# A change to a kernel

A Trainium2 kernel in raw Bass. Each change is traced through the code before it is run; then its result is given, and at the end why.

## The kernel

This version passes the check below. Parts that the changes do not touch are left out, as marked.

~~~python
from contextlib import ExitStack
import concourse.bass as bass
from concourse import mybir
F32 = mybir.dt.float32
F32R = mybir.dt.float32r
BF16 = mybir.dt.bfloat16
I32 = mybir.dt.int32
U8 = mybir.dt.uint8
ALU = mybir.AluOpType
ACT = mybir.ActivationFunctionType
AX = mybir.AxisListType.X
P = 128
def flamingo_gated_layer(nc, x, ctx_768, mask, g_xattn, g_ffn, ln_x_g, ln_x_b, ln_l_g, ln_l_b, qn_g, kn_g,
                         Wq, Wkv, Wlkv, Wo, bo, w_router, w1, b1, w2, b2, out):
    B, S, D = x.shape
    _, SC, DC = ctx_768.shape
    DH = qn_g.shape[0]
    H = Wq.shape[0] // DH
    NE = w_router.shape[1]
    HID = w1.shape[2]
    T = S // P
    NT = T + 1
    EC = D // P
    QK = 2 * H * DH
    HALF = S // 2
    HT = T // 2
    GROUPS_W = 6
    LATENT_GROUPS = 2 * EC
    GROUPS = LATENT_GROUPS + 2
    KT = NT
    NI = H * KT
    BLOCK = 32
    OUT_SLOTS = 3
    NP_RING = 3
    POOL_LO = (17, 19, 25, 27)
    AHEAD = 2
    EPS, RMS_EPS = 1e-5, 1e-8
    SCALE = float(DH) ** -0.5
    SAFE = 60.0
    TM = 256
    MH = TM // P
    NTOK = B * S
    REGION = NTOK + TM
    ROW = D + 2
    HC = HID // P
    NTILES = 2 * NTOK // TM + NE - 1
    routed = nc.dram_tensor("routed", (NE * REGION, ROW), F32).ap()
    total = nc.dram_tensor("total", (NTOK + TM, D), F32).ap()
    persistent = ExitStack()
    with persistent, nc.allow_non_contiguous_dma(reason="columns of parameters, a few bytes each"):
        pad_rows = persistent.enter_context(nc.sbuf_tensor("pad_rows", [P, MH, ROW], F32))
        pad_at = persistent.enter_context(nc.sbuf_tensor("pad_at", [P, NE], I32))
        tile_count = persistent.enter_context(nc.sbuf_tensor("tile_count", [P, 1], I32))
        tile_row = persistent.enter_context(nc.sbuf_tensor("tile_row", [P, NTILES], I32))
        tile_switch = persistent.enter_context(nc.sbuf_tensor("tile_switch", [P, NTILES], I32))
# ... lines 56 to 66 stand in the diff
        w2_hi, w2_lo = (flat(K1)[:, k * HC * D:(k + 1) * HC * D].rearrange("p (c d) -> p c d", c=HC) for k in range(2))
        w1_parts = [tuple(w[:, :, k * HID // 2:(k + 1) * HID // 2] for w in (w1_raw, w1_hi, w1_lo)) for k in range(2)]
        w2_parts = [tuple(w[:, k * HC // 2:(k + 1) * HC // 2, :] for w in (w2_raw, w2_hi, w2_lo)) for k in range(2)]
        with ExitStack() as ctx:
            def sb(name, shape, dt=F32):
                return ctx.enter_context(nc.sbuf_tensor(name, shape, dt))
            def sem(name):
                return ctx.enter_context(nc.semaphore(name))
# ... lines 75 to 90 left out
            qg_row = sb("qg_row", [P, DH])
            kg_row = sb("kg_row", [P, DH])
# ... lines 93 to 101 left out
            token_id = sb("token_id", [P, T])
            cr = sb("cr", [SC, DC])
            mask_u8 = sb("mask_u8", [SC, 1], U8)
            mask_bias = sb("mask_bias", [SC, 1])
            stats = sb("stats", [P, NT, 6])
            mv = sb("mv", [P, NT, 2])
            var_in = sb("var_in", [P, NT])
# ... lines 109 to 115 stand in the diff
            lc_lo = sb("lc_lo", [P, 2, P], F32R)
            big = sb("big", [P, 2 * T * ROW])
            qk_sb = sb("qk_sb", [P, 3, QK])
            sq = sb("sq", [P, 2, QK])
            ss = sb("ss", [P, 2, 8])
            ssm = sb("ssm", [P, 2, 8])
            rr = sb("rr", [P, 2, 8])
            qkd = sb("qkd", [P, 2, 2 * QK])
            K2 = sb("K2", [P, H // 2, S + P], F32R)
            V_hi = sb("V_hi", [P, KT, H // 2 * 3 * DH], F32R)
            V_lo = sb("V_lo", [P, KT, H // 2 * 3 * DH], F32R)
# ... lines 127 to 150 left out
            den_inv = sb("den_inv", [P, HALF // BLOCK])
# ... lines 152 to 159 left out
            row_f = sb("row_f", [P, NTILES])
# ... lines 161 to 163 left out
            p_f32 = [qk_sb[:, 0:2, :].rearrange("p t d -> p (t d)"), sq[:].rearrange("p t d -> p (t d)")]
            p_hi = [ln_hi[:, 1, :], p_ring_hi[:, 0, :], p_ring_hi[:, 1, :]]
            p_lo = [ln_lo[:, 1, :], p_ring_lo[:, 0, :], p_ring_lo[:, 1, :]]
            den = lnf[:].rearrange("p t d -> p (t d)")
# ... lines 168 to 173 left out
            rows = [big[:, k * T * ROW:(k + 1) * T * ROW].rearrange("p (t r) -> p t r", t=T) for k in range(2)]
            psS = [ctx.enter_context(nc.psum_tensor(f"psS{i}", [P, S], F32)) for i in range(2)]
            psO = [ctx.enter_context(nc.psum_tensor(f"psO{i}", [P, S], F32)) for i in range(2)]
# ... lines 177 to 186 left out
            seq_loaded = sem("seq_loaded")
# ... lines 188 to 192 left out
            xb_ready = sem("xb_ready")
# ... lines 194 to 199 left out
            proj_read = sem("proj_read")
# ... lines 201 to 211 left out
            p_ready_pool = sem("p_ready_pool")
            exp_done = sem("exp_done")
# ... lines 214 to 236 left out
            plan_ready = sem("plan_ready")
            slots_ready = sem("slots_ready")
            scattered = sem("scattered")
            dump_zeroed = sem("dump_zeroed")
            zero_ready = sem("zero_ready")
            raw_loaded = sem("raw_loaded")
# ... lines 243 to 248 stand in the diff
            NPOOL = 17
            ROUTE = 21
            block = ctx.enter_context(nc.Block())
            def load_sequence(sp, b):
                sp.dma_start(xr[:], x[bass.ds(b, 1)].rearrange("a (t p) d -> p (a t) d", p=P)).then_inc(seq_loaded, 16)
                sp.dma_start(cr[:], ctx_768[bass.ds(b, 1)].rearrange("a s d -> (a s) d")).then_inc(seq_loaded, 16)
                sp.dma_start(mask_u8[:], mask[bass.ds(b, 1)].rearrange("a s -> s a")).then_inc(seq_loaded, 16)
            def store_tokens(sp, b):
                sp.wait_ge(x2_ready, b * T + T)
                sp.dma_start(total[bass.ds(b * S, S)].rearrange("(t p) d -> p t d", p=P), xb[:]).then_inc(x2_stored, 16)
            def value_slots(V, t, p):
                return V[0:p, t, :].rearrange("p (i s d) -> p i s d", i=H // 2, s=3)[:, :, 0:3:2, :]
            def halves(odd):
                return (slice(DH, P), slice(0, DH)) if odd else (slice(0, DH), slice(DH, P))
            def turned_heads(t, keep):
                ps, n = psS[t % 2], P if t < T else SC
                pairs = lambda c: ps[keep, c:c + H // 2 * n].rearrange("p (h n) -> p h n", h=H // 2)
                return pairs(0), pairs(H // 2 * P), slice(t * P, t * P + n)
            def wait_probabilities(eng, b, i):
                before = sum(k < i for k in POOL_LO)
                if i in POOL_LO:
                    eng.wait_ge(p_ready_pool, b * len(POOL_LO) + (before + 1))
                else:
                    eng.wait_ge(p_ready, b * (NI - len(POOL_LO)) + (i - before + 1))
# ... lines 273 to 280 stand in the diff
                    eng.sem_inc(passed, 1)
                eng.tensor_scalar(rows[0][:, t, 0:D], xb[:, t, :], mv2[:, t, 0:1], rstd2[:, t:t + 1], ALU.subtract,
                                  ALU.mult).then_inc(y_ready, 1)
            def norm_group(g):
                if g >= LATENT_GROUPS:
                    c = g - LATENT_GROUPS
                    return lnf[:, g % 2, 0:SC], lc_hi[:, c, 0:SC], lc_lo[:, c, 0:SC]
                hb, c = divmod(g, EC)
                cols = slice(hb * HALF, (hb + 1) * HALF)
                return lnf[:, g % 2, :], ln_hi[:, c, cols], ln_lo[:, c, cols]
            def weight_groups():
                f = lambda o, n: o[:, n * HALF:(n + 1) * HALF]
# ... lines 293 to 297 left out
                yield f(psO[0], 0), wc_hi[:, 0, :], wc_lo[:, 0, :]
                yield f(psO[0], 1), wc_hi[:, 1, :], wc_lo[:, 1, :]
            def norm_psum(g):
                if g >= LATENT_GROUPS:
                    return psS[0][:, (g - LATENT_GROUPS) * HALF:(g - LATENT_GROUPS) * HALF + SC]
                hb, c = divmod(g, EC)
                return psS[hb][:, c * HALF:(c + 1) * HALF]
            def scores_psum(i):
                return psS[(i + 1) % 2]
            def out_psum(t):
                n = t % OUT_SLOTS
                return psO[n // 2][:, (n % 2) * HALF:(n % 2) * HALF + D]
            @block.sync
            def _(sp):
# ... lines 312 to 319 left out
                for dst, src in (
# ... lines 321 to 323 left out
                    (qg[0:DH, :], column(qn_g)), (qg[DH:P, :], column(qn_g)),
                    (kg[0:DH, :], column(kn_g)), (kg[DH:P, :], column(kn_g)),
                    (qg_row[:], wide(qn_g).to_broadcast([P, DH])), (kg_row[:], wide(kn_g).to_broadcast([P, DH])),
# ... lines 327 to 332 left out
                sp.dma_start(b1_raw[:], b1[0].rearrange("(c p) -> p c", p=P)).then_inc(raw_loaded, 16)
                sp.dma_start(b2_raw[:], b2[0:1].to_broadcast([P, D])).then_inc(raw_loaded, 16)
                sp.wait_ge(zero_ready, 1)
                sp.dma_start(total[NTOK:NTOK + TM].rearrange("(t p) d -> p t d", p=P),
                             pad_rows[:, :, 0:D]).then_inc(dump_zeroed, 16)
                with sp.Fori(0, B - 1) as b:
# ... lines 339 to 344 left out
                sp.wait_ge(xb_ready, B)
                sp.wait_ge(xn_ready, B * 3)
                sp.dma_start(w1_raw, w1[0].rearrange("(c p) h -> p c h", p=P)).then_inc(raw_loaded, 16)
                store_tokens(sp, B - 1)
                sp.wait_ge(logits_done, B)
                sp.dma_start(w2_raw, w2[0].rearrange("(c p) d -> p c d", p=P)).then_inc(raw_loaded, 16)
                sp.wait_ge(pads_known, 1)
                for e in range(NE):
# ... lines 353 to 358 stand in the diff
            @block.gpsimd
            def _(pool):
                for a, value in ((gx, 0.0), (bx, 0.0), (ident, 0.0), (tri, 1.0), (ones, 1.0), (minus_half, -0.5), (pad_rows, 0.0),
                                 (var_in, 1.0), (base, 0.0)):
                    pool.memset(a[:], value).then_inc(pool_const, 1)
                pool.wait_ge(pool_const, 4)
                pool.affine_select(out=ident[:], in_=ident[:], compare_op=ALU.not_equal, fill=1.0, base=0,
# ... lines 366 to 368 left out
                for a, value in ((wst_c[:, :, DC:2 * P], 0.0), (cn[:, DC:2 * P], 0.0), (lc_hi[:, :, SC:P], 0.0), (lc_lo[:, :, SC:P], 0.0),
                                 (K1[:, :, S + SC:S + P], 0.0), (K2[:, :, S + SC:S + P], 0.0), (V_hi[:], 1.0), (V_lo[:], 0.0)):
# ... lines 371 to 381 left out
                def head_roots(b, with_rows):
                    for t in range(NT):
                        n = 8 if t < T else H
                        p = P if t < T else SC
# ... lines 386 to 395 left out
                def scatter(b):
# ... lines 397 to 399 left out
                    for t in range(T):
                        for k in range(2):
                            pool.indirect_dma_start(routed, bass.IndirectOffsetOnAxis(ap=slot_i[:, k, t:t + 1], axis=0),
                                                    rows[k][:, t, :], None,
                                                    bounds_check=NE * REGION - 1).then_inc(scattered, 16)
# ... lines 405 to 416 left out
                cut_probabilities(0, POOL_LO[0:2])
                norm_root(1)
                cut_probabilities(0, POOL_LO[2:])
                with pool.Fori(1, B) as b:
# ... lines 421 to 427 left out
                    cut_probabilities(b, POOL_LO[0:2])
                    with pool.If(b < B - 1):
                        norm_root(b + 1)
                    cut_probabilities(b, POOL_LO[2:])
                    pool.wait_ge(scattered, b * (32 * T))
                    pool.sem_inc(passed, 1)
                second_root(B - 1)
                scatter(B - 1)
                pool.wait_ge(scattered, B * (32 * T))
            @block.scalar
            def _(act):
                for g, (src, dst, _) in enumerate(weight_groups()):
                    act.wait_ge(wT_done, g + 1)
                    act.activation(dst, src, ACT.Copy).then_inc(w_hi_ready, 1)
                act.wait_ge(consts_loaded, 16 * NCONST)
                act.activation(gate[:], gate_raw[:], ACT.Tanh).then_inc(gate_ready, 1)
                def front(b, with_router):
                    def norm_hi(g):
                        gain, bias = (gl, bl) if g < LATENT_GROUPS else (gx, bx)
                        c = g % EC if g < LATENT_GROUPS else g - LATENT_GROUPS
                        dst, hi, _ = norm_group(g)
# ... lines 449 to 454 left out
                        act.activation(hi, norm_psum(g), ACT.Identity, scale=gain[:, c:c + 1],
                                       bias=bias[:, c:c + 1]).then_inc(ln_hi_ready, 1)
                    def read_projection(t):
# ... lines 458 to 461 left out
                            act.wait_ge(ss_ready, b * NT + (t - 1))
                        o = psO[t % 2]
                        if t < T:
                            act.activation(qk_sb[:, t % 3, :], o[:, 0:QK], ACT.Copy)
                            act.activation(sq[:, t % 2, :], o[:, 0:QK], ACT.Square)
                            act.activation(value_slots(V_hi, t, P), o[:, QK:QK + H * DH].rearrange(
                                "p (i s d) -> p i s d", i=2, s=2), ACT.Copy).then_inc(proj_read, 1)
# ... lines 469 to 476 stand in the diff
                            keep, other = halves(odd)
                            q_src, k_src, cols = turned_heads(t, keep)
                            if t < T:
                                act.activation(Q1[keep, odd:H:2, cols], q_src, ACT.Copy, scale=gqk[keep, 0:1])
                            act.activation(K1[keep, odd:H:2, cols], k_src, ACT.Copy)
                            ins = act.activation(K1[other, odd:H:2, cols], k_src, ACT.Copy)
                        ins.then_inc(qk_hi_ready, 1)
# ... lines 484 to 497 left out
                def turned_rows(b):
                    for hb in range(2):
                        act.wait_ge(yT_done, b * 2 + (hb + 1))
                        act.activation(yT[:, :, hb * HALF:(hb + 1) * HALF],
                                       psO[1 - hb][:].rearrange("p (c n) -> p c n", c=EC), ACT.Copy).then_inc(yT_ready, 1)
# ... lines 503 to 505 left out
                def second_rows(b):
                    act.wait_ge(y_ready, b * T + T)
                    act.activation(rows[1][:, :, 0:D], rows[0][:, :, 0:D], ACT.Copy).then_inc(y2_ready, 1)
                def attention(b, with_router):
                    def attention_hi(c, n):
                        act.wait_ge(o_read, b * 2 * H + (4 * c + 3 + n))
                        cols = slice(n * HALF, (n + 1) * HALF)
                        act.activation(att_hi[:, c, cols], attf[:, c, cols], ACT.Copy).then_inc(att_hi_ready, 1)
                    act.wait_ge(mask_ready, b + 1)
                    for i in range(NI):
                        h, kt = divmod(i, KT)
                        p = P if kt < T else SC
                        bias = shift[:, 0:1] if kt < T else mask_bias[:, 0:1]
                        act.wait_ge(s_done, b * NI + (i + 1))
                        if i >= NP_RING:
                            act.wait_ge(av_done, b * NI + (i - NP_RING + 1))
                        act.activation(p_hi[i % NP_RING][0:p, :], scores_psum(i)[0:p, :], ACT.Exp, bias=bias).then_inc(p_hi_done, 1)
                        if i >= 2:
                            wait_probabilities(act, b, i - 2)
                        act.activation(p_f32[i % 2][0:p, :], scores_psum(i)[0:p, :], ACT.Exp, bias=bias).then_inc(exp_done, 1)
# ... lines 526 to 533 left out
                with act.Fori(1, B) as b:
                    front(b, True)
                    attention(b, True)
                turned_rows(B - 1)
                router_exp(B - 1)
                second_rows(B - 1)
                act.wait_ge(raw_loaded, 64)
                for raw, hi, _ in w1_parts + w2_parts:
                    act.activation(hi, raw, ACT.Copy).then_inc(first_hi_ready, 1)
            @block.vector
            def _(dve):
                def norm_stats(b, part):
                    if part == 0:
                        dve.wait_ge(seq_loaded, b * 48 + 48)
                        dve.bn_stats(stats[0:SC, T, :], cr[:])
                    for t in range(part * HT, part * HT + HT):
                        dve.bn_stats(stats[:, t, :], xr[:, t, :]).then_inc(stat_ready, 1)
                def norm_variance(b):
# ... lines 552 to 555 left out
                    dve.bn_aggr(mv[0:SC, T, :], stats[0:SC, T, :]).then_inc(mv_ready, 1)
                    dve.wait_ge(mv_ready, b + 1)
                    dve.tensor_scalar(var_in[:, 0:T], mv[:, 0:T, 1], 1.0 + EPS, EPS * EPS, ALU.mult, ALU.add)
                    dve.tensor_scalar(var_in[0:SC, T:NT], mv[0:SC, T, 1:2], EPS, None, ALU.add).then_inc(var_ready, 1)
                def norm_rows(b, part):
                    if part == 0:
                        dve.wait_ge(rstd_ready, b + 1)
                        dve.tensor_scalar(cn[:, 0:DC], cr[:], mv[0:SC, T, 0:1], rstd[0:SC, T:NT], ALU.subtract,
                                          ALU.mult).then_inc(xn_ready, 1)
                    for t in range(part * HT, part * HT + HT):
                        ins = dve.tensor_scalar(xn[:, t, :], xr[:, t, :], mv[:, t, 0:1], rstd[:, t:t + 1], ALU.subtract, ALU.mult)
                    ins.then_inc(xn_ready, 1)
                NORM_STEPS = (17, 18, 19, 25, 27)
                def norm_part(b, n):
                    if n < 2:
                        norm_stats(b, n)
                    elif n == 2:
                        norm_variance(b)
                    else:
                        norm_rows(b, n - 3)
                def mask_to_bias(b, first=False):
                    if not first:
                        dve.wait_ge(exp_done, b * NI)
# ... lines 579 to 581 left out
                    dve.tensor_tensor(mask_bias[:], mask_bias[:], shift[0:SC, :], ALU.min).then_inc(mask_ready, 1)
                def norm_lo(b, g):
                    dve.wait_ge(ln_hi_ready, b * GROUPS + (g + 1))
                    src, hi, lo = norm_group(g)
                    dve.tensor_tensor(lo, src, hi.bitcast(F32), ALU.subtract).then_inc(ln_ready, 1)
                def front(b, with_last):
                    def mean_squares(t):
                        p, n = (P, 8) if t < T else (SC, H)
                        dve.wait_ge(proj_read, b * NT + (t + 1))
                        if t >= 2:
                            dve.wait_ge(rr_ready, b * NT + (t - 1))
                        dve.tensor_reduce(ss[0:p, t % 2, 0:n], sq[0:p, t % 2, 0:n * DH].rearrange("p (h d) -> p h d", d=DH),
                                          AX, ALU.add).then_inc(ss_ready, 1)
                        dve.wait_ge(ss_ready, b * NT + (t + 1))
                        dve.tensor_scalar(ssm[0:p, t % 2, 0:n], ss[0:p, t % 2, 0:n], 1.0 / DH, RMS_EPS * RMS_EPS, ALU.mult,
                                          ALU.max).then_inc(ssm_ready, 1)
                        v0 = QK if t < T else H * DH
                        dve.tensor_tensor(value_slots(V_lo, t, p),
                                          psO[t % 2][0:p, v0:v0 + H * DH].rearrange("p (i s d) -> p i s d", i=H // 2, s=2),
                                          value_slots(V_hi, t, p).bitcast(F32), ALU.subtract).then_inc(v_ready, 1)
                    def scale_heads(t):
                        p, n = (P, 8) if t < T else (SC, H)
# ... lines 604 to 606 left out
                        ins = dve.tensor_tensor(
                            qkd[0:p, t % 2, 0:n * DH].rearrange("p (h d) -> p h d", d=DH),
                            qk_sb[0:p, t % 3, 0:n * DH].rearrange("p (h d) -> p h d", d=DH),
                            rr[0:p, t % 2, 0:n].unsqueeze(2).to_broadcast([p, n, DH]), ALU.mult)
                        ins.then_inc(qkd_ready, 1)
                    def heads_lo(t):
                        dve.wait_ge(qk_hi_ready, b * NT + (t + 1))
                        for odd in range(2):
                            keep, other = halves(odd)
                            q_src, k_src, cols = turned_heads(t, keep)
                            if t < T:
                                dve.scalar_tensor_tensor(
                                    out=Q1[other, odd:H:2, cols], in0=q_src, scalar=gqk[keep, 0:1],
                                    in1=Q1[keep, odd:H:2, cols].bitcast(F32), op0=ALU.mult, op1=ALU.subtract)
                            ins = dve.tensor_tensor(K2[keep, :, cols], k_src, K1[keep, odd:H:2, cols].bitcast(F32), ALU.subtract)
# ... lines 622 to 637 left out
                def attention(b, between):
                    def denominators(h, n):
                        v0 = 0 if h % 2 == 0 else DH
                        d0 = DH - v0
                        cols = slice(n * HALF, (n + 1) * HALF)
                        dve.wait_ge(av_done, b * NI + KT * (h + 1))
                        if h > 0:
                            dve.wait_ge(o_read, b * 2 * H + (2 * h + n - 1))
                        dve.transpose(den[d0:d0 + DH, cols], psO[h % 2][d0:d0 + DH, cols]).then_inc(den_step, 1)
                        dve.wait_ge(den_step, b * 4 * H + (4 * h + 2 * n + 1))
                        dve.reciprocal(den_inv[v0:v0 + DH, :], den[d0:d0 + DH, n * HALF:(n + 1) * HALF:BLOCK]).then_inc(den_step, 1)
                    def quotients(h, n):
                        v0 = 0 if h % 2 == 0 else DH
                        cols = slice(n * HALF, (n + 1) * HALF)
                        dve.wait_ge(den_step, b * 4 * H + (4 * h + 2 * n + 2))
                        dve.transpose(den[v0:v0 + DH, cols].rearrange("p (k j) -> p k j", j=BLOCK),
                                      den_inv[v0:v0 + DH, :].unsqueeze(2).to_broadcast([DH, HALF // BLOCK, BLOCK])).then_inc(den_ready, 1)
                        dve.wait_ge(den_ready, b * 2 * H + (2 * h + n + 1))
                        dve.tensor_tensor(attf[v0:v0 + DH, h // 2, cols], psO[h % 2][v0:v0 + DH, cols], den[v0:v0 + DH, cols],
                                          ALU.mult).then_inc(o_read, 1)
                    def attention_lo(c, n):
                        cols = slice(n * HALF, (n + 1) * HALF)
                        dve.wait_ge(att_hi_ready, b * 2 * EC + (2 * c + n + 1))
                        dve.tensor_tensor(att_lo[:, c, cols], attf[:, c, cols], att_hi[:, c, cols].bitcast(F32),
                                          ALU.subtract).then_inc(att_ready, 1)
                    for i in range(NI):
                        if i not in POOL_LO:
                            probabilities_lo(dve, b, i).then_inc(p_ready, 1)
                        h, kt = divmod(i, KT)
                        if h >= 1 and kt in (2, 4):
                            denominators(h - 1, kt // 2 - 1)
                        if h >= 1 and kt in (3, 5):
                            quotients(h - 1, kt // 2 - 1)
# ... lines 671 to 705 left out
                def router_logits(b):
                    then_step = stepper(b, 0)
                    dve.wait_ge(logits_done, b + 1)
                    then_step(dve.tensor_copy(lg[:], psO[1][:, 0:T * NE].rearrange("p (t e) -> p t e", t=T)))
                    then_step(dve.tensor_reduce(lmax[:], lg[:], AX, ALU.max))
                    then_step(dve.tensor_tensor(lz[:], lg[:], wide(lmax[:]), ALU.subtract))
# ... lines 712 to 738 left out
                def router_slots(b):
                    then_step = stepper(b, 18)
                    dve.wait_ge(rank_done, b + 1)
                    for t in range(T):
                        dve.tensor_tensor(base[:, t + 1, :], base[:, t, :], psO[1][:, HALF + t * NE:HALF + (t + 1) * NE],
                                          ALU.add).then_inc(base_ready, 1)
                        dve.wait_ge(base_ready, b * (T + 2) + (t + 1))
                    then_step(dve.tensor_tensor(slot[:], psO[1][:, 0:T * NE].rearrange("p (t e) -> p t e", t=T), base[:, 0:T, :], ALU.add))
# ... lines 747 to 769 left out
                dve.tensor_scalar(region0[:], iota_i[:, 0:8], float(REGION), None, ALU.mult).then_inc(dve_const, 1)
                for g, (src, hi, lo) in enumerate(weight_groups()):
                    dve.wait_ge(w_hi_ready, g + 1)
                    dve.tensor_tensor(lo, src, hi.bitcast(F32), ALU.subtract).then_inc(w_ready, 1)
# ... lines 774 to 784 left out
                dve.tensor_scalar(shift[:], shift[:], -SCALE * DH, SAFE, ALU.mult, ALU.add).then_inc(dve_const, 1)
# ... lines 786 to 790 left out
                dve.tensor_scalar(pad_rows[:, :, D:D + 1].rearrange("p m a -> p (m a)"), iota_i[:, 8:8 + MH],
# ... lines 792 to 796 left out
                def next_norm(i):
                    if i in NORM_STEPS:
                        norm_part(1, NORM_STEPS.index(i))
                attention(0, next_norm)
                with dve.Fori(1, B) as b:
# ... lines 802 to 809 left out
                    def router_and_norm(i):
# ... lines 811 to 820 left out
                        if i in NORM_STEPS:
                            with dve.If(b < B - 1):
                                norm_part(b + 1, NORM_STEPS.index(i))
                    attention(b, router_and_norm)
                for t in range(T):
                    residual(B - 1, t)
                    second_stats(B - 1, t)
                second_variance(B - 1)
                for t in range(T):
                    normed_row(dve, B - 1, t)
                router_steps(B - 1)
# ... lines 832 to 840 left out
                then_plan(dve.tensor_scalar(tiles_i[:], count, float(TM - 1), None, ALU.add))
                then_plan(dve.tensor_scalar(tiles_i[:], tiles_i[:], TM.bit_length() - 1, None, ALU.arith_shift_right))
                then_plan(dve.tensor_scalar(tiles[:], tiles_i[:], 1.0, None, ALU.max))
                dve.tensor_scalar(jump[:], tiles[:], -float(TM), float(REGION), ALU.mult, ALU.add)
                then_plan(dve.tensor_copy(ends[:, 0:1], tiles[:, 0:1]))
                for e in range(1, NE):
                    then_plan(dve.tensor_tensor(ends[:, e:e + 1], ends[:, e - 1:e], tiles[:, e:e + 1], ALU.add))
                then_plan(dve.tensor_tensor(begun[:], wide_e(tile_id[:]), wide_t(ends[:]), ALU.is_ge))
                then_plan(dve.tensor_tensor(jumped[:], begun[:], wide_t(jump[:]), ALU.mult))
# ... lines 850 to 856 stand in the diff
                then_plan(dve.tensor_reduce(last_f[:], begun[:, :, 0:NE - 1], AX, ALU.add))
                dve.tensor_copy(tile_count[:], ends[:, NE - 1:NE])
                then_plan(dve.scalar_tensor_tensor(out=tile_switch[:], in0=expert_f[:], scalar=1.0, in1=last_f[:], op0=ALU.add,
                                                   op1=ALU.mult))
                for k, (raw, hi, lo) in enumerate(w1_parts + w2_parts):
                    dve.wait_ge(first_hi_ready, k + 1)
                    dve.tensor_tensor(lo, raw, hi.bitcast(F32), ALU.subtract).then_inc(first_cut, 1)
            @block.tensor
            def _(pe):
# ... lines 866 to 870 left out
                turned = [(psS[0], c * HALF + j * P, rows_qk[j][:, c * P:(c + 1) * P], c) for c in range(EC) for j in range(4)]
                turned += [(psS[1], c * D + j * P, rows_v[j][:, c * P:(c + 1) * P], 2) for c in range(EC) for j in range(2)]
                turned += [(psS[1], HALF + c * D + j * P, wst_o[:, j, c * P:(c + 1) * P], 3) for c in range(EC) for j in range(2)]
                turned += [(psO[0], c * HALF + j * P, wst_c[:, j, c * P:(c + 1) * P], 4 + c) for c in range(2) for j in range(4)]
                for n, (ps, col, src, g) in enumerate(turned):
                    ins = pe.transpose(ps[:, col:col + P], src, ident[:])
# ... lines 877 to 879 left out
                def passes(o, parts):
                    for n, (l, r) in enumerate(parts):
                        ins = pe.matmul(o, l, r, start=(n == 0), stop=(n == len(parts) - 1))
                    return ins
                def turn_latents(b, first=False):
# ... lines 885 to 887 left out
                    for hb in range(2):
                        pe.wait_ge(xn_ready, b * 3 + (hb + 2))
                        for c in range(EC):
                            for t in range(HT):
                                ins = pe.transpose(psS[hb][:, c * HALF + t * P:c * HALF + (t + 1) * P],
                                                   xn[:, hb * HT + t, c * P:(c + 1) * P], ident[:])
                            ins.then_inc(xT_done, 1)
                def front(b, with_router):
                    def turn_context():
# ... lines 897 to 900 left out
                        for c in range(2):
                            pe.transpose(psS[0][:, c * HALF:c * HALF + SC], cn[:, c * P:(c + 1) * P], ident[0:SC, 0:SC]).then_inc(xT_done, 1)
                    def project(t):
# ... lines 904 to 909 left out
                        o = psO[t % 2]
                        if t < T:
                            cols = slice(t * P, (t + 1) * P)
                            pairs = lambda f: [p for c in range(EC) for p in (
                                (ln_hi[:, c, cols], w_hi[:, c, f]), (ln_hi[:, c, cols], w_lo[:, c, f]),
                                (ln_lo[:, c, cols], w_hi[:, c, f]))]
                            passes(o[:, 0:QK], pairs(slice(0, QK)))
                            passes(o[:, QK:QK + H * DH], pairs(slice(QK, QK + H * DH))).then_inc(proj_done, 1)
                        else:
                            passes(o[:, 0:2 * H * DH], [p for c in range(2) for p in (
                                (lc_hi[:, c, :], wc_hi[:, c, :]), (lc_hi[:, c, :], wc_lo[:, c, :]),
                                (lc_lo[:, c, :], wc_hi[:, c, :]))]).then_inc(proj_done, 1)
                    def turn_heads(t):
# ... lines 923 to 929 left out
                        p, n = (P, H) if t < T else (SC, H // 2)
                        for j in range(n):
                            col = j * P if t < T else H // 2 * P + j * SC
                            ins = pe.transpose(psS[t % 2][:, col:col + p], qkd[0:p, t % 2, j * P:(j + 1) * P], ident[0:p, 0:p])
# ... lines 934 to 943 left out
                def turn_rows(b, hb):
                    pe.wait_ge(y_ready, b * T + HT * (hb + 1))
                    for c in range(EC):
                        for t in range(HT):
                            ins = pe.transpose(psO[1 - hb][:, c * HALF + t * P:c * HALF + (t + 1) * P],
                                               rows[0][:, hb * HT + t, c * P:(c + 1) * P], ident[:])
                    ins.then_inc(yT_done, 1)
                def logits(b):
                    for t in range(T):
                        if t % HT == 0:
                            pe.wait_ge(yT_ready, b * 2 + (t // HT + 1))
                        ins = passes(psO[1][:, t * NE:(t + 1) * NE], [(yT[:, c, t * P:(t + 1) * P], router[:, c, :]) for c in range(EC)])
                    ins.then_inc(logits_done, 1)
                def ranks(b):
                    pe.wait_ge(chosen_ready, b + 1)
                    pe.matmul(psO[1][:, 0:T * NE], tri[:], chosen[:], start=True, stop=True)
                    pe.matmul(psO[1][:, HALF:HALF + T * NE], ones[:], chosen[:], start=True, stop=True).then_inc(rank_done, 1)
                def attention(b, with_router):
                    def scores(i):
                        h, kt = divmod(i, KT)
# ... lines 964 to 967 left out
                        keys = slice(kt * P, (kt + 1) * P)
                        for n in range(2):
                            pe.matmul(scores_psum(i)[:, n * HALF:(n + 1) * HALF], K1[:, h, keys], Q1[:, h, n * HALF:(n + 1) * HALF],
                                      start=True, stop=False)
                        rows_hi = slice(0, DH) if h % 2 == 0 else slice(DH, P)
                        for n in range(2):
                            ins = pe.matmul(scores_psum(i)[:, n * HALF:(n + 1) * HALF], K2[rows_hi, h // 2, keys],
                                            Q1[rows_hi, h, n * HALF:(n + 1) * HALF], start=False, stop=True)
                        ins.then_inc(s_done, 1)
                    def values(i):
                        h, kt = divmod(i, KT)
                        wait_probabilities(pe, b, i)
                        if kt == 0 and h >= 2:
# ... lines 981 to 993 stand in the diff
                            scores(i)
                        if with_router and i == 1:
                            logits(b - 1)
                        if with_router and i == 8:
                            ranks(b - 1)
                        if with_router and i == KT + AHEAD:
# ... lines 1000 to 1003 left out
                def project_out(b):
                    for t in range(T):
# ... lines 1006 to 1009 left out
                        cols = slice(t * P, (t + 1) * P)
                        passes(out_psum(t), [p for c in range(EC) for p in (
                            (att_hi[:, c, cols], wo_hi[:, c, :]), (att_hi[:, c, cols], wo_lo[:, c, :]),
                            (att_lo[:, c, cols], wo_hi[:, c, :]))]).then_inc(o_done, 1)
# ... lines 1014 to 1016 left out
                with pe.Fori(1, B) as b:
                    turn_latents(b)
                    project_out(b - 1)
                    front(b, True)
                    attention(b, True)
                project_out(B - 1)
                for hb in range(2):
                    pe.wait_ge(x2_ready, B * T)
                    turn_rows(B - 1, hb)
# ... lines 1026 to 1034 stand in the diff
    TM = MH * P
    REGION = routed.shape[0] // NE
    NTOK = REGION - TM
    NQ = HC // 2
    tile_count, tile_row, tile_switch = plan
    b1_raw, b2_raw, w1_raw, w2_raw = raw
    w1_parts, w2_parts = parts
    (w1_hi, w1_lo), (w2_hi, w2_lo) = cut_weights
    NTILES = tile_row.shape[1]
    with ExitStack() as ctx:
        def sb(name, shape, dt=F32):
            return ctx.enter_context(nc.sbuf_tensor(name, shape, dt))
        def sem(name):
# ... lines 1048 to 1054 stand in the diff
        g_hi = sb("g_hi", [P, HC, TM], F32R)
        g_lo = sb("g_lo", [P, HC, TM], F32R)
        meta_next = sb("meta_next", [P, MH, 2])
        meta_now = sb("meta_now", [P, MH, 2])
        token_i = sb("token_i", [P, MH], I32)
        y1 = sb("y1", [P, MH, D])
        y_out = sb("y_out", [P, MH, D])
# ... lines 1062 to 1068 stand in the diff
        xT_hi_ready = sem("xT_hi_ready")
        xT_ready = sem("xT_ready")
        raw_loaded = sem("raw_loaded2")
        w_hi_ready = sem("w_hi_ready2")
        w1_ready = sem("w1_ready")
        w1_pool_ready = sem("w1_pool_ready")
        w2_ready = sem("w2_ready")
# ... lines 1076 to 1088 left out
        PARTS = len(w1_parts) + len(w2_parts)
        def next_expert(eng, t):
            return eng.value_load(tile_switch[0:1, bass.ds(t, 1)], min_val=0, max_val=NE - 1)
        def count_of(eng):
            return eng.value_load(tile_count[0:1, 0:1], min_val=1, max_val=NTILES)
        block = ctx.enter_context(nc.Block())
        @block.sync
        def _(sp):
            def load(t):
# ... lines 1098 to 1105 stand in the diff
            sp.wait_ge(x_loaded, tiles * 16)
            sp.sem_inc(passed, 1)
            sp.wait_ge(added, tiles * 32)
            sp.dma_start(out.rearrange("b s d -> (b s) d"), total[0:NTOK]).then_inc(out_stored, 16)
            sp.wait_ge(out_stored, 16)
        @block.gpsimd
        def _(pool):
            pool.sem_inc(rows_free, 1)
            pool.sem_inc(w1_pool_ready, 1)
            def load_expert(e):
                pool.dma_start(w1_raw, w1[bass.ds(e, 1)].rearrange("a (c p) h -> p (a c) h", p=P)).then_inc(raw_loaded, 16)
                pool.dma_start(w2_raw, w2[bass.ds(e, 1)].rearrange("a (c p) d -> p (a c) d", p=P)).then_inc(raw_loaded, 16)
                pool.dma_start(b1_raw[:], b1[bass.ds(e, 1)].rearrange("a (c p) -> p (a c)", p=P)).then_inc(raw_loaded, 16)
                pool.dma_start(b2_raw[:], b2[bass.ds(e, 1)].to_broadcast([P, D])).then_inc(raw_loaded, 16)
            pool.wait_ge(w_cut, 1)
            pool.wait_ge(b1_taken, 1)
            pool.wait_ge(x_loaded, 16)
            load_expert(1)
            tiles = count_of(pool)
            with pool.Fori(0, NTILES) as t, pool.If(t < tiles):
                expert = next_expert(pool, t)
                with pool.If(expert > 0):
                    pool.wait_ge(w_hi_ready, expert * PARTS + len(w1_parts))
                    raw, hi, lo = w1_parts[1]
                    pool.tensor_tensor(lo, raw, hi.bitcast(F32), ALU.subtract).then_inc(w1_pool_ready, 1)
# ... lines 1131 to 1135 left out
                for m in range(MH):
                    pool.indirect_dma_start(total, bass.IndirectOffsetOnAxis(ap=token_i[:, m:m + 1], axis=0), y_out[:, m, :],
                                            None, bounds_check=NTOK + TM - 1, compute_op=ALU.add).then_inc(added, 16)
# ... lines 1139 to 1150 left out
        def _(act):
            act.sem_inc(gelu_done, HC)
            act.sem_inc(w_hi_ready, PARTS)
            def turned_hi(t):
                act.wait_ge(xT_done, t + 2)
                act.activation(xT_hi[:], psX[:], ACT.Copy).then_inc(xT_hi_ready, 1)
            act.activation(b1_col[:], b1_raw[:], ACT.Copy).then_inc(b1_taken, 1)
# ... lines 1158 to 1160 left out
            with act.Fori(0, NTILES) as t, act.If(t < tiles):
                for c in range(HC):
# ... lines 1163 to 1166 left out
                    act.activation(g32[:, q % 2, (c % 2) * TM:(c % 2 + 1) * TM], psH[q][:, (c % 2) * TM:(c % 2 + 1) * TM],
# ... lines 1168 to 1171 left out
                with act.If(expert > 0):
                    act.wait_ge(raw_loaded, expert * 64)
                    for raw, hi, _ in w1_parts:
                        act.activation(hi, raw, ACT.Copy).then_inc(w_hi_ready, 1)
                    act.wait_ge(gelu_done, t * HC + 2 * HC)
                    act.sem_inc(passed, 1)
                    act.activation(b1_col[:], b1_raw[:], ACT.Copy).then_inc(b1_taken, 1)
                    act.wait_ge(y_done, t * MH + MH)
                    for raw, hi, _ in w2_parts:
                        act.activation(hi, raw, ACT.Copy).then_inc(w_hi_ready, 1)
# ... lines 1182 to 1184 left out
        def _(dve):
# ... lines 1186 to 1188 left out
            def turned_lo(t):
                dve.wait_ge(xT_hi_ready, t + 1)
                dve.tensor_tensor(xT_lo[:], psX[:], xT_hi[:].bitcast(F32), ALU.subtract).then_inc(xT_ready, 1)
            def take_meta(t):
                dve.wait_ge(x_loaded, t * 16 + 16)
                dve.tensor_copy(meta_next[:], xrow[:, :, D:ROW]).then_inc(meta_taken, 1)
            def cut(parts, first, ready):
                for k, (raw, hi, lo) in enumerate(parts):
                    dve.wait_ge(w_hi_ready, first + (k + 1))
                    dve.tensor_tensor(lo, raw, hi.bitcast(F32), ALU.subtract).then_inc(ready, 1)
            def results(t):
                for m in range(MH):
                    dve.wait_ge(y_done, t * MH + (m + 1))
# ... lines 1202 to 1206 left out
                for m in range(MH):
# ... lines 1208 to 1211 left out
            dve.tensor_copy(b2_row[:], b2_raw[:]).then_inc(w_cut, 1)
# ... lines 1213 to 1216 left out
            with dve.Fori(0, NTILES) as t, dve.If(t < tiles):
                for q in range(NQ):
# ... lines 1219 to 1222 left out
                    dve.tensor_tensor(g_lo[:, 2 * q:2 * q + 2, :], g, g_hi[:, 2 * q:2 * q + 2, :].bitcast(F32),
                                      ALU.subtract).then_inc(g_ready, 1)
# ... lines 1225 to 1232 left out
                with dve.If(expert > 0):
                    cut(w1_parts[0:1], expert * PARTS, w1_ready)
                    results(t)
                    dve.tensor_copy(b2_row[:], b2_raw[:]).then_inc(w_cut, 1)
                    cut(w2_parts, expert * PARTS + len(w1_parts), w2_ready)
# ... lines 1238 to 1244 left out
        def _(pe):
            pe.sem_inc(xT_done, 1)
            def turn(t):
                pe.wait_ge(x_loaded, t * 16 + 16)
# ... lines 1249 to 1252 left out
            def first_layer(t):
                pe.wait_ge(xT_ready, t + 1)
                for c in range(HC):
# ... lines 1256 to 1262 left out
                    parts = [p for k in range(EC) for p in ((w1_hi[:, k, f], xT_hi[:, k, :]), (w1_hi[:, k, f], xT_lo[:, k, :]),
# ... lines 1264 to 1267 left out
            def second_layer(t):
                pe.wait_ge(y_read, t + 1)
                for q in range(NQ):
# ... lines 1271 to 1273 left out
                    for m in range(MH):
                        cols = slice(m * P, (m + 1) * P)
# ... lines 1276 to 1306 left out
~~~

## The check

Each version is built for the chip and then run in the instruction-level simulator with its race detector on. The run must end, and the outputs must be finite and agree with the reference within bounds. A version can fail by a data race, a semaphore race, a deadlock, NaN or inf, wrong values, a read of memory that it has not written, or a refusal by the build. The simulator fills memory that was never written with NaN and refuses most reads of bytes that still belong to an earlier tile.

## Change 1, to the kernel above

~~~diff
--- before.py
+++ after.py
@@ -56,11 +56,14 @@
         b1_raw = persistent.enter_context(nc.sbuf_tensor("b1_raw", [P, HC], F32))
         b2_raw = persistent.enter_context(nc.sbuf_tensor("b2_raw", [P, D], F32))
         ident = persistent.enter_context(nc.sbuf_tensor("ident", [P, P], F32))
+        lnf = persistent.enter_context(nc.sbuf_tensor("lnf", [P, 2, HALF], F32))
         xr = persistent.enter_context(nc.sbuf_tensor("xr", [P, T, D], F32))
         xn = persistent.enter_context(nc.sbuf_tensor("xn", [P, T, D], F32))
         Q1 = persistent.enter_context(nc.sbuf_tensor("Q1", [P, H, S], F32R))
         K1 = persistent.enter_context(nc.sbuf_tensor("K1", [P, H, S + P], F32R))
         flat = lambda a: a[:].rearrange("p a b -> p (a b)")
+        xrow = flat(lnf)[:, 0:MH * ROW].rearrange("p (m r) -> p m r", m=MH)
+        x_loaded = persistent.enter_context(nc.semaphore("x_loaded"))
         w1_raw = flat(xr).rearrange("p (c h) -> p c h", c=EC)
         w2_raw = flat(xn).rearrange("p (c d) -> p c d", c=HC)
         w1_hi, w1_lo = (flat(Q1)[:, k * EC * HID:(k + 1) * EC * HID].rearrange("p (c h) -> p c h", c=EC) for k in range(2))
@@ -109,7 +112,6 @@
             rstd = sb("rstd", [P, NT])
             cn = sb("cn", [SC, 2 * P])
             xb = sb("xb", [P, T, D])
-            lnf = sb("lnf", [P, 2, HALF])
             ln_hi = sb("ln_hi", [P, EC, S], F32R)
             ln_lo = sb("ln_lo", [P, EC, S], F32R)
             lc_hi = sb("lc_hi", [P, 2, P], F32R)
@@ -243,6 +245,7 @@
             first_hi_ready = sem("first_hi_ready")
             first_cut = sem("first_cut")
             pads_known = sem("pads_known")
+            rows_known = sem("rows_known")
             pads_filled = sem("pads_filled")
             passed = sem("passed")
             NCONST = 16
@@ -273,8 +276,9 @@
             def probabilities_lo(eng, b, i):
                 p = P if i % KT < T else SC
                 eng.wait_ge(exp_done, b * NI + (i + 1))
-                return eng.tensor_tensor(p_lo[i % NP_RING][0:p, :], p_f32[i % 2][0:p, :],
-                                         p_hi[i % NP_RING][0:p, :].bitcast(F32), ALU.subtract)
+                hi = p_hi[i % NP_RING]
+                lo = p_lo[i % NP_RING] if i % KT < T else hi[SC:2 * SC, :]
+                return eng.tensor_tensor(lo[0:p, :], p_f32[i % 2][0:p, :], hi[0:p, :].bitcast(F32), ALU.subtract)
             def normed_row(eng, b, t):
                 if t == 0:
                     eng.wait_ge(rstd2_ready, b + 1)
@@ -353,6 +357,10 @@
                     at = sp.value_load(pad_at[0:1, e:e + 1], min_val=0, max_val=NE * REGION - TM)
                     sp.dma_start(routed[bass.ds(at, TM)].rearrange("(m p) r -> p m r", p=P), pad_rows[:]).then_inc(pads_filled, 16)
                 sp.wait_ge(pads_filled, 16 * NE)
+                sp.wait_ge(rows_known, 1)
+                row = sp.value_load(tile_row[0:1, 0:1], min_val=0, max_val=NE * REGION - TM)
+                sp.wait_ge(scattered, B * (32 * T))
+                sp.dma_start(xrow, routed[bass.ds(row, TM)].rearrange("(m p) r -> p m r", p=P)).then_inc(x_loaded, 16)
                 sp.wait_ge(x2_stored, 16 * B)
                 sp.wait_ge(dump_zeroed, 16)
                 sp.wait_ge(raw_loaded, 64)
@@ -469,8 +477,10 @@
                         else:
                             act.activation(qk_sb[0:SC, t % 3, 0:H * DH], o[0:SC, 0:H * DH], ACT.Copy)
                             act.activation(sq[0:SC, t % 2, 0:H * DH], o[0:SC, 0:H * DH], ACT.Square)
-                            act.activation(value_slots(V_hi, t, SC), o[0:SC, H * DH:2 * H * DH].rearrange(
-                                "p (i s d) -> p i s d", i=2, s=2), ACT.Copy).then_inc(proj_read, 1)
+                            for rows_of in (slice(0, SC), slice(SC, 2 * SC)):
+                                ins = act.activation(value_slots(V_hi[rows_of], t, SC), o[0:SC, H * DH:2 * H * DH].rearrange(
+                                    "p (i s d) -> p i s d", i=2, s=2), ACT.Copy)
+                            ins.then_inc(proj_read, 1)
                     def heads_hi(t):
                         act.wait_ge(qkT_done, b * NT + (t + 1))
                         for odd in range(2):
@@ -850,7 +860,7 @@
                 then_plan(dve.tensor_reduce(row_f[:], jumped[:], AX, ALU.add))
                 then_plan(dve.scalar_tensor_tensor(out=row_f[:], in0=tile_id[:], scalar=float(TM), in1=row_f[:], op0=ALU.mult,
                                                    op1=ALU.add))
-                dve.tensor_copy(tile_row[:], row_f[:])
+                dve.tensor_copy(tile_row[:], row_f[:]).then_inc(rows_known, 1)
                 dve.tensor_reduce(expert_f[:], begun[:, :, 0:NE - 1], AX, ALU.add)
                 then_plan(dve.tensor_scalar(tile_id[:], tile_id[:], 1.0, None, ALU.add))
                 then_plan(dve.tensor_tensor(begun[:], wide_e(tile_id[:]), wide_t(ends[:]), ALU.is_equal))
@@ -981,13 +991,14 @@
                             pe.wait_ge(o_read, b * 2 * H + 2 * (h - 1))
                         p = P if kt < T else SC
                         v0 = (3 * (h // 2) + h % 2) * DH
-                        vh, vl = V_hi[0:p, kt, v0:v0 + P], V_lo[0:p, kt, v0:v0 + P]
+                        vh, vl = V_hi[:, kt, v0:v0 + P], V_lo[0:p, kt, v0:v0 + P]
                         ph, pl = p_hi[i % NP_RING], p_lo[i % NP_RING]
+                        products = [(vh, ph), (vh, pl), (vl, ph[0:p])] if kt < T else [(vh, ph), (vl, ph[0:p])]
                         for n in range(2):
                             cols = slice(n * HALF, (n + 1) * HALF)
-                            for k, (v, pr) in enumerate(((vh, ph), (vh, pl), (vl, ph))):
-                                ins = pe.matmul(psO[h % 2][:, cols], v, pr[0:p, cols], start=(kt == 0 and k == 0),
-                                                stop=(kt == KT - 1 and k == 2))
+                            for k, (v, pr) in enumerate(products):
+                                ins = pe.matmul(psO[h % 2][:, cols], v, pr[:, cols], start=(kt == 0 and k == 0),
+                                                stop=(kt == KT - 1 and k == len(products) - 1))
                         ins.then_inc(av_done, 1)
                     for i in range(NI + AHEAD):
                         if i < NI:
@@ -1026,9 +1037,9 @@
                 logits(B - 1)
                 ranks(B - 1)
         experts_phase(nc, (tile_count, tile_row, tile_switch), pad_rows, ident,
-                      (b1_raw, b2_raw, w1_raw, w2_raw), ((w1_hi, w1_lo), (w2_hi, w2_lo)), (w1_parts, w2_parts),
+                      xrow, x_loaded, (b1_raw, b2_raw, w1_raw, w2_raw), ((w1_hi, w1_lo), (w2_hi, w2_lo)), (w1_parts, w2_parts),
                       w1, b1, w2, b2, routed, total, out)
-def experts_phase(nc, plan, pad_rows, ident, raw, cut_weights, parts, w1, b1, w2, b2, routed, total, out):
+def experts_phase(nc, plan, pad_rows, ident, xrow, x_loaded, raw, cut_weights, parts, w1, b1, w2, b2, routed, total, out):
     NE, D, HID = w1.shape
     EC, HC = D // P, HID // P
     MH, ROW = pad_rows.shape[1:]
@@ -1048,7 +1059,6 @@
             return ctx.enter_context(nc.semaphore(name))
         b1_col = sb("b1_col", [P, HC])
         b2_row = sb("b2_row", [P, D])
-        xrow = sb("xrow", [P, MH, ROW])
         xT_hi = sb("xT_hi", [P, EC, TM], F32R)
         xT_lo = sb("xT_lo", [P, EC, TM], F32R)
         g32 = sb("g32", [P, 2, 2 * TM])
@@ -1062,7 +1072,6 @@
         psH = [ctx.enter_context(nc.psum_tensor(f"psH{i}", [P, 2 * TM], F32)) for i in range(NQ)]
         psX = ctx.enter_context(nc.psum_tensor("psX", [P, EC, TM], F32))
         psY = [ctx.enter_context(nc.psum_tensor(f"psY{i}", [P, 512], F32)) for i in range(MH)]
-        x_loaded = sem("x_loaded")
         xT_done = sem("xT_done2")
         meta_taken = sem("meta_taken")
         meta_moved = sem("meta_moved")
@@ -1098,8 +1107,7 @@
                 row = sp.value_load(tile_row[0:1, bass.ds(t, 1)], min_val=0, max_val=NE * REGION - TM)
                 sp.wait_ge(xT_done, t + 1)
                 sp.wait_ge(meta_taken, t + 1)
-                sp.dma_start(xrow[:], routed[bass.ds(row, TM)].rearrange("(m p) r -> p m r", p=P)).then_inc(x_loaded, 16)
-            load(0)
+                sp.dma_start(xrow, routed[bass.ds(row, TM)].rearrange("(m p) r -> p m r", p=P)).then_inc(x_loaded, 16)
             tiles = count_of(sp)
             with sp.Fori(1, NTILES) as t, sp.If(t < tiles):
                 load(t)
~~~

### Trace

1. The hunks, in order.
- `lnf` becomes persistent; `xrow` is a view of its first MH*ROW elements; `x_loaded` becomes persistent.
- The scoped `lnf` is removed.
- New semaphore `rows_known`.
- `probabilities_lo`: for the context tile the low part goes to `hi[SC:2 * SC, :]` of the `p_hi` slot.
- Sync queue, first block: waits on `rows_known` and `scattered`, then loads tile 0 into `xrow` with `x_loaded` += 16.
- `read_projection`, context tile: `V_hi` values are written to partitions 0:SC and SC:2SC.
- `tile_row` copy increments `rows_known`.
- `values`: `vh` spans all partitions; the context tile uses two products.
- `experts_phase` takes `xrow` and `x_loaded`; its own versions and `load(0)` are removed.

2. Shapes. The input sizes are not printed and are derived here.
- `halves` uses `slice(DH, P)`, so DH = 64. `ss` holds 8 heads for q and k, so H = 4 and QK = 512.
- The `turned` list puts EC chunks at stride HALF and uses two output row blocks, so EC = 2 and D = 256.
- `bn_stats` and the `c * HALF + t * P` layout give HALF = HT*128. `sq` flattened is 2*QK = 1024 = S, so T = 8, KT = 9, NI = 36, HALF = 512.
- SC is not printed. The new product contracts `V_hi[:, kt]` over 128 partitions against `ph[:, cols]`, which is right only if 2*SC = 128. `turned_heads` and `ident[0:SC, 0:SC]` allow SC = 64. The trace proceeds with SC = 64 and records it as inferred.

3. Does `xrow` fit? MH*ROW = 2*258 = 516 of 1024 fp32 elements. The rearrange gives [128, 2, 258], the old shape. SBUF use: `lnf` moves 4096 bytes to the persistent stack. The first phase total is unchanged; the second gains 4096 and loses 2064. Growth is small.

4. `probabilities_lo` for i = 8, 17, 26, 35 (kt = 8).
- Slots i % 3 are 2, 2, 2, 2, all `p_ring_hi[:, 1, :]`.
- Inputs `p_f32[i % 2][0:64]` and `hi[0:64]` both start at partition 0. The output `hi[64:128]` starts at 64 and is F32R like the old `p_lo`.
- The Trainium skill, "VectorE: DVE Perf Modes", states that the back end compares the start partitions of the SBUF inputs only. For i = 8, 26, 35 the vector engine runs it, and those inputs agree.
- i = 17 is in `POOL_LO = (17, 19, 25, 27)`, and 17 % 9 = 8. The body of `cut_probabilities` is left out. `wait_probabilities` takes `p_ready_pool` for that i, and the vector loop skips it, so GpSimd produces it.
- Question: may a GpSimd `tensor_tensor` read partitions 0:64 and write 64:128? The Trainium skill, "GPSIMD Engine Reference", says core k works on partitions 16k to 16k+15 for ordinary elementwise work. It does not state that the build refuses a shifted output, nor what the simulator does with one. This is an open risk, with H the likely form.

5. Write-after-read on `hi[64:128]`. The previous reader is `values(i - 3)` on the PE.
- Scalar runs `act.wait_ge(av_done, b * NI + (i - NP_RING + 1))`, then the hi exp, then the f32 exp with `exp_done`.
- The subtract waits for `exp_done >= b * NI + i + 1`. For i = 8: `av_done >= 6` covers values(5), then `exp_done >= 9`.
- The last scalar write of those partitions was the exp of i = 5, consumed by values(5). The chain orders both.
- The next writer is the exp of i = 11, behind `av_done >= 9`, which covers values(8). For i = 35, slot 2 is next written at i = 2 of batch b+1 with no `av_done` wait. Scalar's `attention_hi` waits on `o_read`, and the next front's projection chain follows values(35) on the PE. The slot's rows 0:64 already relied on that chain, and `s_done` for the new batch comes from matmuls later than values(35), which complete in order.

6. The PE read. `wait_probabilities(pe, b, i)` waits on the subtract's increment, which now covers rows 64:128 of `ph`. Rows 0:64 were read by that same subtract, after the hi exp.
- Arithmetic: (vh, ph) over 128 rows gives vh·p_hi + vh·p_lo when the values are duplicated; (vl, ph[0:64]) adds the third term.
- The ones slots of `V_hi` come from `(V_hi[:], 1.0)` on all partitions, so the denominator receives p_hi + p_lo, as before.
- `start` stays at kt = 0, k = 0; `stop` falls at k = 1 for kt = 8. For kt < T, `ph[0:128]` is unchanged.

7. The duplicated value write. `value_slots(V_hi[rows_of], t, SC)` slices [0:64] of the partition slice. The scalar engine reads PSUM partitions 0:64 and writes SBUF 64:128; `K1[other, ...]` from `k_src` has the same shift on this engine, and both ends start at a quadrant boundary.
- `proj_read` still rises once per tile, on the last activation; scalar's queue is FIFO.
- The earlier reader of `V_hi[64:128, 8]` is values(35) of the prior batch. The write follows the projection matmuls of this batch, issued later on the PE. The waits at the head of `read_projection` are left out.

8. The new load against `lnf` and `den`.
- Vector accesses to `den` and `lnf` precede the plan. `rows_known` fires on the `tile_row` copy, after the `then_plan` steps. The residual and router steps between depend on `o_done`, which needs `att_ready`, which follows `o_read` of the last quotients.
- Scalar writes to `lnf` in `norm_hi` are consumed by `norm_lo` long before. The DMA therefore lands after all of them.

9. The load's source.
- `value_load(tile_row[0:1, 0:1])` stands behind `rows_known >= 1`, one increment only.
- Pads: `pads_filled >= 16 * NE`, the full count.
- Scatter: each batch adds 2*T*16 = 256, and the wait `B * (32 * T)` is the final total, so only all completions meet it.
- Deadlock? `scatter(B - 1)` needs slots and rows from vector and scalar, none of which wait on this point of the sync queue. The weight loads feeding `raw_loaded` are issued earlier.

10. `x_loaded` across blocks. Nothing printed waits for the load before the first block ends, and the semaphore persists. Second-block waits `x_loaded >= t * 16 + 16` see 16 for t = 0; the loop adds loads 1 to tiles-1, ending at `tiles * 16`. The removed `load(0)` took waits `xT_done >= 1` and `meta_taken >= 1`, which guarded nothing for tile 0. `xrow` is persistent, so no second-phase tile takes its bytes.

11. Weighing. No race, deadlock or count mismatch follows from the printed lines. The riskiest access is the GpSimd subtract for i = 17 with a shifted output. Its ordering is closed by `eng.wait_ge(exp_done, b * NI + (i + 1))` and `wait_probabilities`; its legality is not settled by any printed line. SC = 64 is inferred. The forecast is a pass, with a build refusal as the main alternative.

Verdict before the run: it passes the check (chance of passing: 60 in 100).

### Result

The version failed with a data race.

~~~text
RaceCondition: Serialization hazard (Pool instruction with Q7 core 4 writing SBUF partitions 64-79 then Pool instruction with Q7 core 0 writing SBUF partitions 64-79): the earlier instruction is Pool instruction #39 and engine Pool is only synchronized with Pool instructions through #38 when the current instruction issues; two Q7 cores both reading, or both writing, the same 16 SBUF partitions at the same time can corrupt data and hang the Pool engine (seen on trn2 hardware). Make the Pool engine wait for the earlier instruction's completion before it issues the current one.
Earlier instruction:
I-312 :  PL TensorTensor wait:S[seq_loaded]>=48 out=[dt.float32@xb_set:[[2048, 128], [1, 2048]]] in=[dt.float32@xr_set:[[2048, 128], [1, 2048]], dt.float32@tbo_set:[[256, 128], [0, 8], [1, 256]]] op=AluOpType.add  update:S[xb_ready]++1
Current instruction:
I-314 :  PL TensorTensor wait:S[exp_done]>=18 out=[dt.float32r@p_ring_hi_set+132096:[[2048, 64], [1, 1024]]] in=[dt.float32@sq_set:[[1024, 64], [1, 1024]], dt.float32@p_ring_hi_set+1024:[[2048, 64], [1, 1024]]] op=AluOpType.subtract  update:S[p_ready_pool]++1
~~~

## Trying a fix

Pool instruction #39, the `xb` add on 128 partitions, writes partitions 64-79 with Q7 core 4. I-314, the subtract for i = 17 (`exp_done` >= 18), writes `p_ring_hi` from partition 64, so its core 0 serves those partitions. Pool is synchronized only through #38; `exp_done` does not cover the add. The line `lo = ... else hi[SC:2 * SC, :]` set this off: 17 = 9 + 8 has kt = 8, and `POOL_LO` gives it to Pool. A repair can wait before the i = 17 subtract, past left-out lines, or keep shifted outputs off Pool. Vector has no Q7 cores and already runs i = 8, 26 and 35. Replacing 17 by 18, kt = 0, mends this.

~~~diff
--- before.py
+++ after.py
@@ -33,5 +33,5 @@
     OUT_SLOTS = 3
     NP_RING = 3
-    POOL_LO = (17, 19, 25, 27)
+    POOL_LO = (18, 19, 25, 27)
     AHEAD = 2
     EPS, RMS_EPS = 1e-5, 1e-8
~~~

With 18, 19, 25 and 27, kt is 0, 1, 7 and 0, so every Pool subtract starts at partition 0. Both counts keep their totals, since `wait_probabilities` and the vector loop derive them from `POOL_LO`. The exp of i = 20 waits for Pool's 18, while vector can still reach i = 19 for `norm_variance`. The main risks are a left-out step tied to 17, and a second fault in the early `xrow` load or the duplicated values; a pass is more likely. Chance of passing: 80 in 100.

The patched version passed the check.

The run confirms that the version without a shifted output on Pool passes; the patched version was not run on a chip. The patch cures the fault and adds no wait. It moves Pool's turn from i = 17 to i = 18, so vector runs every subtract from i = 0 to 17, and Pool takes 18 and 19. That the i = 19 subtract follows directly rests on the left-out body of `cut_probabilities`. `probabilities_lo` has no guard against a later `POOL_LO` index with kt = 8.

## Why change 1 failed

Two Q7 cores may not both write, or both read, the same 16 partitions at once, even in different tensors; this rule comes from the message. The Trainium skill, "GPSIMD Engine Reference", says consecutive Pool instructions are no barrier between cores. Before the change the output was `p_lo[i % NP_RING][0:p, :]`, unshifted, so each core kept its partitions. The message reports corruption and hangs on trn2 hardware; no chip run of this kernel is shown.

The trace in hindsight. Step 4 found the instruction and its shifted output but asked only about legality: "This is an open risk, with H the likely form." It never turned the shift into cores. The map it took, core k on partitions 16k to 16k+15, is false for the shifted output, because the cores are counted from the operand's start partition. The page it cited warns that consecutive Pool instructions do not order the cores, and `probabilities_lo` shows one wait, on scalar's `exp_done`, and none on a Pool semaphore. Step 11 then took the wait as enough: "Its ordering is closed by `eng.wait_ge(exp_done, b * NI + (i + 1))`". That covers the buffer's data, not the preceding Pool instruction, so its "No race" was not established for this subtract. The `xb` add itself is in lines left out. Step 5 traced only i = 8 and 35. The inferred SC = 64 agrees with the message's 64 partitions, and the patched version showed no second fault.

To carry over. When a change shifts an operand's partitions, as in a helper that takes the engine as an argument, list which calls run on GpSimd and map input and output partitions to Q7 cores, counted from the operand's start partition.
